# A change to a kernel

A Trainium2 kernel in raw Bass. Each change is traced through the code before it is run; then its result is given, and at the end why.

## The inputs

The reference program's inputs, by name, type and shape:

~~~text
x: float32 [32, 256, 512]
ctx_512: float32 [32, 256, 256]
L0_xattn_Wq: float32 [512, 512]
L0_xattn_bq: float32 [512]
L0_xattn_Wk: float32 [256, 512]
L0_xattn_bk: float32 [512]
L0_xattn_Wv: float32 [256, 512]
L0_xattn_bv: float32 [512]
L0_xattn_gamma: float32 [512]
L0_xattn_beta: float32 [512]
L1_xattn_Wq: float32 [512, 512]
L1_xattn_bq: float32 [512]
L1_xattn_Wk: float32 [256, 512]
L1_xattn_bk: float32 [512]
L1_xattn_Wv: float32 [256, 512]
L1_xattn_bv: float32 [512]
L1_xattn_Wo: float32 [512, 512]
L1_xattn_bo: float32 [512]
~~~

## The kernel

This version passes the check below. Parts that the changes do not touch are left out, as marked.

~~~python
from contextlib import ExitStack
import concourse.bass as bass
from concourse import mybir
F32 = mybir.dt.float32
F32R = mybir.dt.float32r
ALU = mybir.AluOpType
ACT = mybir.ActivationFunctionType
AX_X = mybir.AxisListType.X
P = 128
BANKS = 8
LOWEST = -3.4028235e38
EPS = 1e-6
FRONT = {"xT", "cT", "rb", "y", "s0", "rs", "wc", "pr"}
def tiles(name, n):
    return [(name, k) for k in range(n)]
STEADY = (tiles("xT", 4) + tiles("cT", 2) + tiles("y", 2) + tiles("nT", 4) + tiles("rb", 1) + tiles("s0", 2)
# ... lines 17 to 25 stand in the diff
        if t[0] in ("rb", "rs"):
            bank[t] = (turn + 3) % BANKS
# ... lines 28 to 35 stand in the diff
    return [t for t in order if t[0] in FRONT]
def insert_after(order, tile, extra):
# ... lines 38 to 44 stand in the diff
    def __init__(self, pairs, known, j=None):
        self.pairs, self.known, self.j = pairs, known, j
        self.front = j is not None or known < pairs
        self.back = j is not None or known > 0
        self.parity = known % 2
    def times(self, per, plus):
        return self.known * per + plus if self.j is None else self.j * (2 * per) + (self.known * per + plus)
    def loads(self):
        n = 16 * (self.known // 2 + 1)
        return n if self.j is None else self.j * 16 + n
    def fill(self, tile):
        b = BANK[tile]
        def upto(order, end):
            return sum(1 for t in order[:end] if BANK[t] == b)
        if self.j is None and self.known == 0:
            return upto(FIRST, FIRST.index(tile) + 1)
        order = LAST if self.j is None and self.known == self.pairs else STEADY
        steady = upto(STEADY, len(STEADY))
        return self.times(steady, upto(FIRST, len(FIRST)) - steady + upto(order, order.index(tile) + 1))
def two_cross_attentions(nc, x, ctx, wq0, bq0, wk0, bk0, wv0, bv0, gamma, beta,
                         wq1, bq1, wk1, bk1, wv1, bv1, wo1, bo1, out):
    S, T, D = x.shape
    M, C = ctx.shape[1:]
    PAIRS = S // 2
    KD, KC = D // P, C // P
    J = 2 * T // P
    RT, RM = T // P, M // P
    SCALE = float(D) ** -0.5
    assert (T, M, D, C) == (256, 256, 512, 256) and wq0.shape == (D, D)
# ... lines 74 to 76 left out
    with ExitStack() as whole:
        def sb(name, shape, dt=F32, scope=whole):
            return scope.enter_context(nc.sbuf_tensor(name, shape, dt))
        def pair(name, shape, scope=whole):
            return sb(name + "_hi", shape, F32R, scope), sb(name + "_lo", shape, F32R, scope)
        def sem(name):
            return whole.enter_context(nc.semaphore(name))
        psum = [whole.enter_context(nc.psum_tensor(f"bank{b}", [P, 512], F32)) for b in range(BANKS)]
        ident = sb("ident", [P, P])
        ones_r = sb("ones_r", [P, P], F32R)
        WQK = [pair("wqk0", [P, KD, C]), pair("wqk1", [P, KD, C])]
        WV0 = pair("wv0", [P, KC, D])
# ... lines 89 to 91 left out
        u_b = [sb("u0_b", [P, D]), sb("u1_b", [P, D])]
        bv0_rows = sb("bv0_rows", [P, D], F32R)
# ... lines 94 to 96 left out
        gscale = sb("gscale", [P, KD])
# ... lines 98 to 103 left out
        RS = sb("rs", [P, J * P], F32R)
# ... lines 105 to 117 left out
        with ExitStack() as stage0:
            wq0_sb = sb("wq0_sb", [P, KD, D], scope=stage0)
            wk0_sb = sb("wk0_sb", [P, KC, D], scope=stage0)
            wv0_sb = sb("wv0_sb", [P, KC, D], scope=stage0)
            wqT0 = sb("wqT0", [P, KD, D], scope=stage0)
            wkT0 = sb("wkT0", [P, KD, C], scope=stage0)
            bv0_b = sb("bv0_b", [P, D], scope=stage0)
            bv0_hi = sb("bv0_hi", [P, D], F32R, scope=stage0)
# ... lines 126 to 129 left out
        with ExitStack() as stage1:
            wq1_sb = sb("wq1_sb", [P, KD, D], scope=stage1)
            wqT1 = sb("wqT1", [P, KD, D], scope=stage1)
            wk1_sb = sb("wk1_sb", [P, KC, D], scope=stage1)
            wkT1 = sb("wkT1", [P, KD, C], scope=stage1)
            wv1_sb = sb("wv1_sb", [P, KC, D], scope=stage1)
            wvT1 = sb("wvT1", [P, KD, C], scope=stage1)
            wo1_sb = sb("wo1_sb", [P, KD, D], scope=stage1)
            bo1_b = sb("bo1_b", [P, D], scope=stage1)
            bq0_b = sb("bq0_b", [P, D], scope=stage1)
            bk0_b = sb("bk0_b", [P, D], scope=stage1)
            bq1_b = sb("bq1_b", [P, D], scope=stage1)
            bk1_b = sb("bk1_b", [P, D], scope=stage1)
            betaq = sb("betaq", [P, KD], scope=stage1)
            dots = [sb(f"dots{n}", [P, KD + KC + 1], scope=stage1) for n in range(2)]
        NT = pair("nT", [P, KD, J * P])
        Y1 = pair("y1", [P, KC, J * P])
        PT = pair("pt", [P, 2, RM, T])
        PC = pair("pc", [P, 2, KC, T])
        E1 = sb("e1", [P, 2, RT, M])
        R = sb("r", [P, J, D])
        filled = [sem(f"filled{b}") for b in range(BANKS)]
        emptied = [sem(f"emptied{b}") for b in range(BANKS)]
        x_loaded = [sem("x_even_loaded"), sem("x_odd_loaded")]
# ... lines 154 to 161 stand in the diff
        beta_ready = sem("beta_ready")
        prep_hi = sem("prep_hi")
        hi = {n: sem(f"{n}_hi_ready") for n in ("xT", "cT", "cn", "y", "w", "wc", "nT", "y1", "pt", "pc")}
        cn_lo, w_lo = sem("cn_lo_ready"), sem("w_lo_ready")
        r0_ready, r0s_ready, exp0_ready = sem("r0_ready"), sem("r0s_ready"), sem("exp0_ready")
        mx0_ready, neg0_ready, rinv0_ready = sem("mx0_ready"), sem("neg0_ready"), sem("rinv0_ready")
        bv0_rounded, bv0_zeroed, bv0_ready = sem("bv0_rounded"), sem("bv0_zeroed"), sem("bv0_ready")
        rs_hi_ready = sem("rs_hi_ready")
        stats_ready, mv_ready = sem("stats_ready"), sem("mv_ready")
        var_ready, rstd_ready, n_ready = sem("var_ready"), sem("rstd_ready"), sem("n_ready")
        prod_ready, r1_ready = sem("prod_ready"), sem("r1_ready")
        mx1_ready, top1_ready, neg1_ready, rinv1_ready = (sem("mx1_ready"), sem("top1_ready"),
                                                          sem("neg1_ready"), sem("rinv1_ready"))
        scaled_ready, resid_ready = sem("scaled_ready"), sem("resid_ready")
        block = whole.enter_context(nc.Block())
        def at(tile):
            return psum[BANK[tile]]
        def wait_filled(eng, it, name, k=0):
            eng.wait_ge(filled[BANK[name, k]], it.fill((name, k)))
        def wait_emptied(eng, it, name, k=0):
            eng.wait_ge(emptied[BANK[name, k]], it.fill((name, k)))
        def run(eng, iteration):
            iteration(Iteration(PAIRS, 0))
            with eng.Fori(0, (PAIRS - 2) // 2) as j:
                iteration(Iteration(PAIRS, 1, j))
                iteration(Iteration(PAIRS, 2, j))
            iteration(Iteration(PAIRS, PAIRS - 1))
            iteration(Iteration(PAIRS, PAIRS))
        @block.sync
        def _(sp):
            def known_early(it, value):
                if it.j is not None:
                    sp.compute_val(value)
                return value
            def rows_of(t, start):
# ... lines 197 to 203 stand in the diff
            sp.dma_start(XN[0][:], rows_of(x_rows, 0)).then_inc(x_loaded[0], 16)
            sp.dma_start(ctxn[:], rows_of(ctx_rows, 0)).then_inc(ctx_loaded, 16)
            sp.dma_start(wv0_sb[:], wv0.rearrange("(k p) e -> p k e", p=P)).then_inc(loaded["wv0"], 16)
            for t, v in ((bv0_b, bv0), (gamma_b, gamma), (beta_b, beta), (bo1_b, bo1)):
                sp.dma_start(t[:], v.partition_broadcast(P)).then_inc(rows_in_or_stored, 16)
            sp.dma_start(wq1_sb[:], wq1.rearrange("(k p) e -> p k e", p=P)).then_inc(loaded["wq1"], 16)
            for t, v in ((bq1_b, bq1), (bk1_b, bk1)):
                sp.dma_start(t[:], v.partition_broadcast(P)).then_inc(loaded["rows1"], 16)
            with nc.allow_non_contiguous_dma("two vectors, one element per partition"):
                for t, v in ((gamma_col, gamma), (bv1_col, bv1)):
                    sp.dma_start(t[:], by_partition(v)).then_inc(loaded["cols"], 16)
            sp.dma_start(wk1_sb[:], wk1.rearrange("(k p) e -> p k e", p=P)).then_inc(loaded["wk1"], 16)
            sp.dma_start(wv1_sb[:], wv1.rearrange("(k p) e -> p k e", p=P)).then_inc(loaded["wv1"], 16)
            sp.dma_start(wo1_sb[:], wo1.rearrange("(k p) e -> p k e", p=P)).then_inc(loaded["wo1"], 16)
            def iteration(it):
                more = it.j is not None or it.known < PAIRS - 1
                if more:
                    upcoming = known_early(it, it.times(J * P, J * P))
                    cT_filled = known_early(it, it.fill(("cT", KC - 1)))
                    cn_cut = known_early(it, it.times(1, 1))
                if it.back:
                    finished = known_early(it, it.times(J * P, -J * P))
                    n_made = known_early(it, it.times(J, 0))
                    out_made = [known_early(it, it.fill(("out", j))) for j in range(J)]
                if more:
                    if it.back:
                        sp.wait_ge(n_ready, n_made)
                    sp.dma_start(XN[1 - it.parity][:], rows_of(x_rows, upcoming))\
                        .then_inc(x_loaded[1 - it.parity], 16)
                    sp.wait_ge(filled[BANK["cT", KC - 1]], cT_filled)
                    sp.wait_ge(cn_lo, cn_cut)
                    sp.dma_start(ctxn[:], rows_of(ctx_rows, upcoming)).then_inc(ctx_loaded, 16)
                if it.back:
                    for j in range(J):
                        sp.wait_ge(emptied[BANK["out", j]], out_made[j])
                    sp.dma_start(rows_of(out_rows, finished), R[:]).then_inc(rows_in_or_stored, 16)
            run(sp, iteration)
            sp.wait_ge(rows_in_or_stored, 16 * (ROWS + PAIRS))
        @block.tensor
        def _(pe):
            def begin(it, name, k=0):
# ... lines 245 to 247 left out
                return at((name, k))
            def end(mm, name, k=0):
                mm.then_inc(filled[BANK[name, k]], 1)
            def passes(w, m):
                return ((w[0], m[0]), (w[0], m[1]), (w[1], m[0]))
            def product(dst, terms, last=True, first=True):
                for n, (w, m) in enumerate(terms):
                    mm = pe.matmul(dst, w, m, start=first and n == 0, stop=last and n == len(terms) - 1)
                return mm
            def transposes(it, name, k, blocks):
                dst = begin(it, name, k)
                for n, src in enumerate(blocks):
                    mm = pe.transpose(dst[:, n * P:(n + 1) * P], src, ident[:])
                end(mm, name, k)
            def weight_products(it, L, wqT, wkT):
                for h in range(KD):
                    wait_emptied(pe, it, f"wqT{L}", h)
                for h in range(KC):
                    wait_emptied(pe, it, f"wkT{L}", h)
                for g in range(KD // 2):
                    dst = begin(it, f"wqk{L}", g)
                    for h in range(2):
                        k = 2 * g + h
                        mm = product(dst[:, h * C:(h + 1) * C],
                                     [(wqT[:, e, k * P:(k + 1) * P], wkT[:, e, :]) for e in range(KD)])
# ... lines 273 to 301 stand in the diff
                pe.wait_ge(u_ready, 2)
                spread(it, "u1", terms[1])
            def prepare1c(it):
                for g in range(2):
                    wait_emptied(pe, it, "wvT1", g)
                pe.wait_ge(loaded["wo1"], 16)
                pe.wait_ge(loaded["cols"], 16 * 2)
                for c in range(KC):
                    dst = begin(it, "wvo", c)
                    end(product(dst[:, :D], [(wvT1[:, h, c * P:(c + 1) * P], wo1_sb[:, h, :])
                                             for h in range(KD)]), "wvo", c)
                dst = begin(it, "bo1")
                end(product(dst[:, :D], [(bv1_col[:, h:h + 1].to_broadcast([P, P]), wo1_sb[:, h, :])
                                         for h in range(KD)]), "bo1")
            def transpose_inputs(it):
                xn = XN[it.parity]
                pe.wait_ge(x_loaded[it.parity], it.loads())
                for k in range(KD):
                    transposes(it, "xT", k, [xn[:, j, k * P:(k + 1) * P] for j in range(J)])
                pe.wait_ge(ctx_loaded, it.times(16, 16))
                for c in range(KC):
                    transposes(it, "cT", c, [ctxn[:, j, c * P:(c + 1) * P] for j in range(J)])
# ... lines 324 to 327 left out
            def project(it, name, source, wqk, src):
                dst = [begin(it, name, c) for c in range(KC)]
                for k in range(KD):
                    wait_emptied(pe, it, source, k)
                    for c in range(KC):
                        w = [h[:, k, c * P:(c + 1) * P] for h in wqk]
                        mm = product(dst[c][:], passes(w, [h[:, k, :] for h in src]),
                                     first=k == 0, last=k == KD - 1)
                        if k == KD - 1:
                            end(mm, name, c)
# ... lines 338 to 340 left out
            def scores0(it):
# ... lines 342 to 346 left out
                for b in range(2):
                    dst = begin(it, "s0", b)
                    for mt in range(RM):
# ... lines 350 to 355 left out
                        mm = product(part, terms)
                    end(mm, "s0", b)
            def scores1(it):
# ... lines 359 to 361 left out
                for b in range(2):
                    dst = begin(it, "s1", b)
                    for tt in range(RT):
# ... lines 365 to 369 left out
                        mm = product(dst[:, tt * M:(tt + 1) * M], terms)
                    end(mm, "s1", b)
            def weigh(it, name, b, cn, probs):
                dst = begin(it, name, b)
                for ct in range(KC):
# ... lines 375 to 378 left out
                    mm = product(dst[:, ct * T:(ct + 1) * T], terms)
                end(mm, name, b)
# ... lines 381 to 385 left out
            def row_sums(it):
                dst = begin(it, "rs")
                end(product(dst[:], [(ones_r[:], h[:, :, mt, :]) for mt in range(RM) for h in W]), "rs")
# ... lines 389 to 391 left out
            def apply(it, name, source, j, left, right):
# ... lines 393 to 399 left out
                if name == "pr":
                    if j == 0:
                        wait_emptied(pe, it, "rs")
                    terms.append((RS[:, j * P:(j + 1) * P], bv0_rows[:]))
                end(product(dst[:], terms), name, j)
            def iteration(it):
                begin_it = it.j is None and it.known == 0
                if begin_it:
                    prepare0(it)
                if it.front:
                    transpose_inputs(it)
                    project(it, "y", "xT", WQK[0], XT)
                if begin_it:
                    prepare1a(it)
                if it.back:
                    transpose_n(it)
                if it.front:
                    spread_r0(it)
                    scores0(it)
                if begin_it:
                    prepare1b(it)
                if it.back:
                    project(it, "y1", "nT", WQK[1], NT)
                if it.front:
# ... lines 424 to 431 stand in the diff
                    if begin_it:
                        pe.wait_ge(wv0_ready, 1)
                        pe.wait_ge(bv0_ready, 3)
                    apply(it, "pr", "wc", 0, WC, WV0)
                    apply(it, "pr", "wc", 1, WC, WV0)
                if it.back:
                    transpose_probs(it, 0)
                    transpose_probs(it, 1)
                for b in range(2):
                    if it.front:
                        apply(it, "pr", "wc", 2 + b, WC, WV0)
# ... lines 443 to 452 stand in the diff
            def round_bank(it, name, k, dst, bias=None, scale=None):
                wait_filled(act, it, name, k)
                if bias is not None:
                    i = act.activation(dst, at((name, k))[:], ACT.Identity, bias=bias)
                elif scale is not None:
                    i = act.activation(dst, at((name, k))[:], ACT.Copy, scale=scale)
                else:
                    i = act.activation(dst, at((name, k))[:], ACT.Copy)
                i.then_inc(hi[name] if name in hi else prep_hi, 1)
            def prep_copy(it, name, k, dst, scale=1.0):
                wait_filled(act, it, name, k)
                src = at((name, k))[:, 0:dst.free_size()] if len(dst.shape) == 2 else at((name, k))[:]
                act.activation(dst, src, ACT.Copy, scale=scale).then_inc(emptied[BANK[name, k]], 1)
            def two(t, g):
                return t[:, 2 * g:2 * g + 2, :].rearrange("p k c -> p (k c)")
            def round_weights(it, L, k, scale):
                g, h = divmod(k, 2)
                wait_filled(act, it, f"wqk{L}", g)
                act.activation(WQK[L][0][:, k, :], at((f"wqk{L}", g))[:, h * C:(h + 1) * C], ACT.Copy,
                               scale=scale).then_inc(prep_hi, 1)
            def prepare0(it):
                for e in range(KD):
# ... lines 475 to 480 stand in the diff
                act.activation(bv0_hi[:], bv0_b[:], ACT.Copy).then_inc(bv0_rounded, 1)
                act.wait_ge(bv0_rounded, 1)
                act.wait_ge(bv0_zeroed, 1)
# ... lines 484 to 504 stand in the diff
            def softmax0(it):
                for b in range(2):
                    act.wait_ge(neg0_ready, it.times(2, b + 1))
                    for mt in range(RM):
                        q = b * RM + mt
                        e = act.activation(E0[:, b, mt, :], E0[:, b, mt, :], ACT.Exp,
                                           bias=neg0[:, q:q + 1], accum_out=sum0[:, q:q + 1])
                    e.then_inc(exp0_ready, 1)
                for b in range(2):
                    act.wait_ge(rinv0_ready, it.times(2, b + 1))
                    for mt in range(RM):
                        q = b * RM + mt
                        act.activation(W[0][:, b, mt, :], E0[:, b, mt, :], ACT.Copy,
                                       scale=rinv0[:, q:q + 1]).then_inc(hi["w"], 1)
            def softmax1(it):
                for b in range(2):
                    act.wait_ge(neg1_ready, it.times(2, b - 1))
                    for tt in range(RT):
                        q = b * RT + tt
                        e = act.activation(E1[:, b, tt, :], at(("s1", b))[:, tt * M:(tt + 1) * M], ACT.Exp,
                                           bias=neg1[:, q:q + 1], accum_out=sum1[:, q:q + 1])
# ... lines 526 to 533 left out
            def iteration(it):
                begin_it = it.j is None and it.known == 0
                if begin_it:
                    prepare0(it)
                if it.front:
                    for k in range(KD):
                        round_bank(it, "xT", k, XT[0][:, k, :])
                    for c in range(KC):
                        round_bank(it, "cT", c, CT[it.parity][0][:, c, :])
                    act.wait_ge(ctx_loaded, it.times(16, 16))
                    act.activation(CN[it.parity][0][:], ctxn[:], ACT.Copy).then_inc(hi["cn"], 1)
                    for c in range(KC):
                        round_bank(it, "y", c, Y[0][:, c, :], bias=ccol[0][:, c:c + 1])
                if begin_it:
                    prepare1a(it)
                if it.back:
                    for k in range(KD):
                        round_bank(it, "nT", k, NT[0][:, k, :])
                if it.front:
                    prep_copy(it, "rb", 0, RB[:])
                if it.back:
                    row_terms(it, (0, 1))
# ... lines 556 to 561 stand in the diff
                    for c in range(KC):
                        round_bank(it, "y1", c, Y1[0][:, c, :], bias=ccol[1][:, c:c + 1])
                if it.front:
                    for b in range(2):
                        round_bank(it, "wc", b, halves(WC[0], b))
                    wait_filled(act, it, "rs")
                    act.activation(RS[:], at(("rs", 0))[:], ACT.Copy).then_inc(rs_hi_ready, 1)
                if begin_it:
                    prepare1c(it)
                if it.back:
                    softmax1(it)
                    for b in range(2):
                        round_bank(it, "pt", b, halves(PT[0], b))
                    for b in range(2):
                        round_bank(it, "pc", b, halves(PC[0], b))
            run(act, iteration)
        @block.vector
        def _(dve):
            rounded = {"prep": 0, "dots": 0}
            def low(it, name, k, dst, high, bias=None, scale=None, per=0, back=0):
                dve.wait_ge(hi[name], it.times(per, k + 1 - back * per))
                src = at((name, k))[:]
                if bias is not None:
                    i = dve.scalar_tensor_tensor(dst, src, bias, high.bitcast(F32), ALU.add, ALU.subtract)
                else:
                    i = dve.tensor_tensor(dst, src, high.bitcast(F32), ALU.subtract)
                i.then_inc(emptied[BANK[name, k]], 1)
            def low_weights(it, name, k, parts, bank_parts, scales):
                rounded["prep"] += len(parts)
                dve.wait_ge(prep_hi, rounded["prep"])
                for (high, lo), src, scale in zip(parts, bank_parts, scales):
                    i = dve.scalar_tensor_tensor(lo, src, scale, high.bitcast(F32), ALU.mult, ALU.subtract)
                i.then_inc(emptied[BANK[name, k]], 1)
            def low_wqk(it, L, scale_of):
                for g in range(KD // 2):
                    bank = at((f"wqk{L}", g))
                    low_weights(it, f"wqk{L}", g, [[h[:, 2 * g + n, :] for h in WQK[L]] for n in range(2)],
                                [bank[:, n * C:(n + 1) * C] for n in range(2)],
                                [scale_of(2 * g + n) for n in range(2)])
            def dot(dst, a, b):
                n = rounded["dots"]
                rounded["dots"] += 1
                if n >= J:
                    dve.wait_ge(dots_ready, n - J + 1)
                i = dve.tensor_tensor_reduce(N[:, n % J, :], a, b, 1.0, 0.0, ALU.mult, ALU.add, dst)
                i.then_inc(dots_ready, 1)
            def dots_done():
                dve.wait_ge(dots_ready, rounded["dots"])
            def wq_bk(L, wq, bk):
                for k in range(KD):
                    dot(dots[L][:, k:k + 1], wq[:, k, :], bk[:])
            def wk_bq(L, wk, bq, bk):
                for c in range(KC):
                    dot(dots[L][:, KD + c:KD + c + 1], wk[:, c, :], bq[:])
                dot(dots[L][:, KD + KC:], bk[:], bq[:])
                dots_done()
                dve.tensor_scalar(ccol[L], dots[L][:, KD:], SCALE, None, ALU.mult).then_inc(c_ready, 1)
            def prepare0(it):
# ... lines 620 to 636 stand in the diff
                dve.tensor_scalar(gscale[:], gamma_col[:], SCALE, None, ALU.mult).then_inc(gscale_ready, 1)
                dve.wait_ge(loaded["wq1"], 16)
                dve.wait_ge(loaded["rows1"], 16 * 2)
                wq_bk(1, wq1_sb, bk1_b)
# ... lines 641 to 646 stand in the diff
                    wait_emptied(dve, it, "wqT1", e)
                    dot(betaq[:, e:e + 1], wqT1[:, e, :], beta_b[:])
                dots_done()
            def prepare1b(it):
# ... lines 651 to 656 stand in the diff
            def prepare1c(it):
                for c in range(KC):
                    low_weights(it, "wvo", c, [[h[:, c, :] for h in WVO]], [at(("wvo", c))[:]], [1.0])
                wait_filled(dve, it, "bo1")
                dve.wait_ge(rows_in_or_stored, 16 * ROWS)
                dve.tensor_tensor(bo1_b[:], at(("bo1", 0))[:, 0:D], bo1_b[:], ALU.add)\
                   .then_inc(emptied[BANK["bo1", 0]], 1)
                wait_emptied(dve, it, "bo1")
                dve.tensor_tensor(beta_b[:], beta_b[:], bo1_b[:], ALU.add).then_inc(beta_ready, 1)
            def row_terms0(it):
                dve.wait_ge(x_loaded[it.parity], it.loads())
                if it.j is None and it.known == 0:
                    wait_emptied(dve, it, "u0")
                for j in range(J):
                    if it.j is not None or it.known or j:
                        dve.wait_ge(r0_ready, it.times(J, j))
                    dve.tensor_tensor_reduce(RB[:], XN[it.parity][:, j, :], u_b[0][:], 1.0, 0.0, ALU.mult,
                                             ALU.add, r0[:, j:j + 1]).then_inc(r0_ready, 1)
                dve.wait_ge(r0_ready, it.times(J, J))
                dve.tensor_scalar(r0s[:], r0[:], ccol[0][:, KC:KC + 1], None, ALU.add).then_inc(r0s_ready, 1)
            def maxima0(it):
                for b in range(2):
                    if b == 0:
                        wait_emptied(dve, it, "rb")
                    wait_filled(dve, it, "s0", b)
                    dve.memset(waited[:, b:b + 1], 0.0)
                    for mt in range(RM):
                        q = b * RM + mt
                        i = dve.tensor_tensor_reduce(E0[:, b, mt, :], at(("s0", b))[:, mt * T:(mt + 1) * T],
# ... lines 686 to 690 left out
                    q = slice(b * RM, (b + 1) * RM)
                    dve.tensor_scalar(neg0[:, q], mx0[:, q], -1.0, None, ALU.mult).then_inc(neg0_ready, 1)
            def maxima1(it):
                s = ccol[1][:, KC:KC + 1]
                dve.wait_ge(r1_ready, it.times(J, 0))
                for b in range(2):
                    wait_filled(dve, it, "s1", b)
                    q = slice(b * RT, (b + 1) * RT)
                    dve.tensor_reduce(mx1[:, q], at(("s1", b))[:].rearrange("p (t m) -> p t m", t=RT), AX_X,
# ... lines 700 to 704 left out
                    dve.scalar_tensor_tensor(neg1[:, q], r1[:, q], s, top1[:, q], ALU.add, ALU.subtract)\
                       .then_inc(neg1_ready, 1)
            def normalise0(it):
                for b in range(2):
                    dve.wait_ge(exp0_ready, it.times(2, b + 1))
                    q = slice(b * RM, (b + 1) * RM)
                    dve.reciprocal(rinv0[:, q], sum0[:, q]).then_inc(rinv0_ready, 1)
                for b in range(2):
                    for mt in range(RM):
                        q = b * RM + mt
                        dve.wait_ge(hi["w"], it.times(2 * RM, q + 1))
                        dve.scalar_tensor_tensor(W[1][:, b, mt, :], E0[:, b, mt, :], rinv0[:, q:q + 1],
                                                 W[0][:, b, mt, :].bitcast(F32), ALU.mult, ALU.subtract)\
                           .then_inc(w_lo, 1)
            def norm_and_output(it):
                xn = XN[it.parity]
                def add(j):
                    wait_filled(dve, it, "pr", j)
                    dve.tensor_tensor(xn[:, j, :], at(("pr", j))[:], xn[:, j, :], ALU.add)\
                       .then_inc(emptied[BANK["pr", j]], 1)
                def statistics(j):
                    wait_emptied(dve, it, "pr", j)
                    dve.bn_stats(stats[:, j, :], xn[:, j, :]).then_inc(stats_ready, 1)
                def aggregate(b):
# ... lines 729 to 731 left out
                    q = slice(b * RT, (b + 1) * RT)
                    dve.tensor_scalar(var_eps[:, q], mv[:, q, 1], EPS, None, ALU.add).then_inc(var_ready, 1)
                def normalise(j):
                    dve.wait_ge(rstd_ready, it.times(2, j // RT + 1))
                    dve.tensor_scalar(N[:, j, :], xn[:, j, :], mv[:, j, 0:1], rstd[:, j:j + 1], ALU.subtract,
                                      ALU.mult).then_inc(n_ready, 1)
                def output(j):
                    wait_filled(dve, it, "out", j)
                    dve.wait_ge(resid_ready, it.times(J, j + 1 - J))
                    dve.scalar_tensor_tensor(R[:, j, :], at(("out", j))[:], rinv1[:, j:j + 1], R[:, j, :],
# ... lines 742 to 790 left out
                return t[:, b].rearrange("p k t -> p (k t)")
            def iteration(it):
                begin_it = it.j is None and it.known == 0
                if begin_it:
                    prepare0(it)
                if it.front:
                    for k in range(KD):
                        low(it, "xT", k, XT[1][:, k, :], XT[0][:, k, :], per=KD)
                    for c in range(KC):
                        low(it, "cT", c, CT[it.parity][1][:, c, :], CT[it.parity][0][:, c, :], per=KC)
                    row_terms0(it)
                    for c in range(KC):
                        low(it, "y", c, Y[1][:, c, :], Y[0][:, c, :], bias=ccol[0][:, c:c + 1], per=KC)
                if begin_it:
                    prepare1a(it)
                if it.back:
                    for k in range(KD):
                        low(it, "nT", k, NT[1][:, k, :], NT[0][:, k, :], per=KD, back=1)
                if it.front:
                    maxima0(it)
                if begin_it:
                    beta_wq1(it)
# ... lines 813 to 818 stand in the diff
                        low(it, "y1", c, Y1[1][:, c, :], Y1[0][:, c, :], bias=ccol[1][:, c:c + 1], per=KC, back=1)
                if it.front:
                    for b in range(2):
                        low(it, "wc", b, halves(WC[1], b), halves(WC[0], b), per=2)
                    dve.wait_ge(rs_hi_ready, it.times(1, 1))
                    q = slice(32, 64)
# ... lines 825 to 842 stand in the diff
            def cut_ctx(it):
                pool.wait_ge(hi["cn"], it.times(1, 1))
                pool.tensor_tensor(CN[it.parity][1][:], ctxn[:], CN[it.parity][0][:].bitcast(F32), ALU.subtract)\
                    .then_inc(cn_lo, 1)
            def rstds(it):
                for b in range(2):
                    pool.wait_ge(var_ready, it.times(2, b + 1))
                    q = slice(b * RT, (b + 1) * RT)
                    pool.tensor_tensor(rstd[:, q], var_eps[:, q], minus_half[:, q], ALU.pow).then_inc(rstd_ready, 1)
            def row_products(it):
                for j in range(J):
                    pool.wait_ge(n_ready, it.times(J, j + 1 - J))
                    if j >= 2:
                        pool.wait_ge(r1_ready, it.times(J, j - 1 - J))
                    pool.tensor_tensor(prod[j % 2][:], N[:, j, :], u_b[1][:], ALU.mult).then_inc(prod_ready, 1)
            def residual(it):
                pool.wait_ge(rows_in_or_stored, it.times(16, 16 * (ROWS - 1)))
                for j in range(J):
                    pool.tensor_tensor(R[:, j, :], N[:, j, :], gamma_b[:], ALU.mult).then_inc(scaled_ready, 1)
                for j in range(J):
                    pool.wait_ge(scaled_ready, it.times(J, j + 1 - J))
                    pool.tensor_tensor(R[:, j, :], R[:, j, :], beta_b[:], ALU.add).then_inc(resid_ready, 1)
# ... lines 865 to 872 left out
            def guarded(it):
                if it.j is None and it.known == 0:
                    iteration(it)
                    wait_emptied(pool, it, "u1")
# ... lines 877 to 898 left out
~~~

## The check

Each version is built for the chip and then run in the instruction-level simulator with its race detector on. The run must end, and the outputs must be finite and agree with the reference within bounds. A version can fail by a data race, a semaphore race, a deadlock, NaN or inf, wrong values, a read of memory that it has not written, or a refusal by the build. The simulator fills memory that was never written with NaN and refuses most reads of bytes that still belong to an earlier tile.

## Change 1, to the kernel above

~~~diff
--- before.py
+++ after.py
@@ -17,9 +17,10 @@
           + tiles("y1", 2) + tiles("wc", 2) + tiles("rs", 1) + tiles("s1", 2) + tiles("pr", 2) + tiles("pt", 2)
           + [("pr", 2), ("pc", 0), ("pr", 3), ("pc", 1)] + tiles("out", 4))
 PREP0 = tiles("wqT0", 4) + tiles("wkT0", 2) + tiles("wqk0", 2) + tiles("u0", 1)
-PREP1A = tiles("wqT1", 4) + tiles("wkT1", 2) + tiles("wvT1", 2)
-PREP1B = tiles("wqk1", 2) + tiles("q1", 1) + tiles("u1", 1)
+PREP1A = tiles("wqT1", 4) + tiles("wkT1", 2)
+PREP1B = tiles("wvT1", 2) + tiles("wqk1", 2) + tiles("q1", 1) + tiles("u1", 1)
 PREP1C = tiles("wvo", 2) + tiles("bo1", 1)
+PREP_BANKS = (7, 0, 1, 2, 3, 4, 5, 6, 7) + (0, 1, 2, 3, 4, 5) + (6, 7, 2, 3, 4, 5) + (6, 7, 3)
 def place_banks():
     bank, turn = {}, 0
     for t in STEADY:
@@ -28,8 +29,7 @@
         else:
             bank[t] = turn % BANKS
             turn += 1
-    for n, t in enumerate(PREP0 + PREP1A + PREP1B + PREP1C):
-        bank[t] = n % BANKS
+    bank.update(zip(PREP0 + PREP1A + PREP1B + PREP1C, PREP_BANKS))
     return bank
 BANK = place_banks()
 def front_only(order):
@@ -38,7 +38,7 @@
     at = order.index(tile) + 1
     return order[:at] + extra + order[at:]
 FIRST = insert_after(insert_after(insert_after(front_only(STEADY), ("y", 1), PREP1A), ("s0", 1), PREP1B),
-                     ("rs", 0), PREP1C)
+                     ("pr", 3), PREP1C)
 FIRST = PREP0 + FIRST
 LAST = [t for t in STEADY if t[0] not in FRONT]
 class Iteration:
@@ -154,8 +154,9 @@
         ctx_loaded = sem("ctx_loaded")
         ROWS = 4
         rows_in_or_stored = sem("rows_in_or_stored")
+        wq0_loaded = [sem(f"wq0_block{k}_loaded") for k in range(KD)]
         loaded = {n: sem(f"{n}_loaded") for n in
-                  ("wq0", "wk0", "wv0", "rows0", "rows1", "cols", "wq1", "wk1", "wv1", "wo1")}
+                  ("wk0", "wv0", "rows0", "rows1", "cols", "wq1", "wk1", "wv1", "wo1")}
         ident_ready, consts_ready, zeroed = sem("ident_ready"), sem("consts_ready"), sem("zeroed")
         wv0_hi, wv0_ready, gscale_ready = sem("wv0_rounded"), sem("wv0_ready"), sem("gscale_ready")
         dots_ready, u_ready, c_ready = sem("dots_ready"), sem("u_ready"), sem("c_ready")
@@ -197,7 +198,8 @@
                 return t[bass.ds(start, J * P), :].rearrange("(j p) d -> p j d", p=P)
             def by_partition(v):
                 return v.rearrange("(k p) -> p k", p=P)
-            sp.dma_start(wq0_sb[:], wq0.rearrange("(k p) e -> p k e", p=P)).then_inc(loaded["wq0"], 16)
+            for k in range(KD):
+                sp.dma_start(wq0_sb[:, k, :], wq0[k * P:(k + 1) * P, :]).then_inc(wq0_loaded[k], 16)
             sp.dma_start(wk0_sb[:], wk0.rearrange("(k p) e -> p k e", p=P)).then_inc(loaded["wk0"], 16)
             for t, v in ((bq0_b, bq0), (bk0_b, bk0)):
                 sp.dma_start(t[:], v.partition_broadcast(P)).then_inc(loaded["rows0"], 16)
@@ -273,29 +275,34 @@
                     end(mm, f"wqk{L}", g)
             def spread(it, name, columns):
                 transposes(it, name, 0, [columns[:, k:k + 1].to_broadcast([P, P]) for k in range(KD)])
+            def transpose_kv(it, name, w, arrived):
+                pe.wait_ge(arrived, 16)
+                for g in range(2):
+                    transposes(it, name, g, [w[:, c, e * P:(e + 1) * P]
+                                             for e in (2 * g, 2 * g + 1) for c in range(KC)])
+            def warm_up():
+                for _ in range(24):
+                    pe.matmul(psum[0][:, 0:P], ones_r[:], ones_r[:], start=True, stop=True)
             def prepare0(it):
                 pe.wait_ge(ident_ready, 2)
-                pe.wait_ge(loaded["wq0"], 16)
-                for e in range(KD):
-                    transposes(it, "wqT0", e, [wq0_sb[:, k, e * P:(e + 1) * P] for k in range(KD)])
-                pe.wait_ge(loaded["wk0"], 16)
-                for g in range(2):
-                    transposes(it, "wkT0", g, [wk0_sb[:, c, e * P:(e + 1) * P]
-                                               for e in (2 * g, 2 * g + 1) for c in range(KC)])
+                for k in range(KD):
+                    pe.wait_ge(wq0_loaded[k], 16)
+                    for e in range(KD):
+                        mm = pe.transpose(at(("wqT0", e))[:, k * P:(k + 1) * P], wq0_sb[:, k, e * P:(e + 1) * P],
+                                          ident[:])
+                        if k == KD - 1:
+                            end(mm, "wqT0", e)
+                transpose_kv(it, "wkT0", wk0_sb, loaded["wk0"])
                 weight_products(it, 0, wqT0, wkT0)
                 pe.wait_ge(u_ready, 1)
                 spread(it, "u0", terms[0])
             def prepare1a(it):
-                for name, t, arrived in (("wqT1", wq1_sb, "wq1"), ("wkT1", wk1_sb, "wk1"), ("wvT1", wv1_sb, "wv1")):
-                    pe.wait_ge(loaded[arrived], 16)
-                    if name == "wqT1":
-                        for e in range(KD):
-                            transposes(it, name, e, [t[:, k, e * P:(e + 1) * P] for k in range(KD)])
-                    else:
-                        for g in range(2):
-                            transposes(it, name, g, [t[:, c, e * P:(e + 1) * P]
-                                                     for e in (2 * g, 2 * g + 1) for c in range(KC)])
+                pe.wait_ge(loaded["wq1"], 16)
+                for e in range(KD):
+                    transposes(it, "wqT1", e, [wq1_sb[:, k, e * P:(e + 1) * P] for k in range(KD)])
+                transpose_kv(it, "wkT1", wk1_sb, loaded["wk1"])
             def prepare1b(it):
+                transpose_kv(it, "wvT1", wv1_sb, loaded["wv1"])
                 weight_products(it, 1, wqT1, wkT1)
                 pe.wait_ge(dots_ready, (KD + KC + 1) + KD + KD)
                 spread(it, "q1", betaq)
@@ -424,8 +431,6 @@
                     weigh0(it, 0)
                     weigh0(it, 1)
                     row_sums(it)
-                if begin_it:
-                    prepare1c(it)
                 if it.back:
                     scores1(it)
                 if it.front:
@@ -443,10 +448,13 @@
                     if it.back:
                         wait_emptied(pe, it, "pt", b)
                         weigh(it, "pc", b, CN[1 - it.parity], PT)
+                if begin_it:
+                    prepare1c(it)
                 if it.back:
                     for j in range(J):
                         apply(it, "out", "pc", j, PC, WVO)
-            pe.wait_ge(consts_ready, 2)
+            pe.wait_ge(consts_ready, 1)
+            warm_up()
             run(pe, iteration)
         @block.scalar
         def _(act):
@@ -475,6 +483,22 @@
                     prep_copy(it, "wqT0", e, wqT0[:, e, :])
                 for g in range(2):
                     prep_copy(it, "wkT0", g, two(wkT0, g))
+                for k in range(KD):
+                    round_weights(it, 0, k, SCALE)
+                prep_copy(it, "u0", 0, u_b[0][:])
+            def prepare1a(it):
+                for e in range(KD):
+                    prep_copy(it, "wqT1", e, wqT1[:, e, :])
+                for g in range(2):
+                    prep_copy(it, "wkT1", g, two(wkT1, g))
+            def prepare1b(it):
+                for g in range(2):
+                    prep_copy(it, "wvT1", g, two(wvT1, g))
+                act.wait_ge(gscale_ready, 1)
+                for k in range(KD):
+                    round_weights(it, 1, k, gscale[:, k:k + 1])
+                prep_copy(it, "u1", 0, u_b[1][:])
+            def cut_v0(it):
                 act.wait_ge(loaded["wv0"], 16)
                 act.activation(WV0[0][:], wv0_sb[:], ACT.Copy).then_inc(wv0_hi, 1)
                 act.wait_ge(rows_in_or_stored, 16 * ROWS)
@@ -484,21 +508,7 @@
                 for row in (0, 32):
                     act.activation(bv0_rows[row:row + 1, :], bv0_hi[row:row + 1, :].bitcast(F32), ACT.Copy)\
                        .then_inc(bv0_ready, 1)
-                for k in range(KD):
-                    round_weights(it, 0, k, SCALE)
-                prep_copy(it, "u0", 0, u_b[0][:])
-            def prepare1a(it):
-                for e in range(KD):
-                    prep_copy(it, "wqT1", e, wqT1[:, e, :])
-                for g in range(2):
-                    prep_copy(it, "wkT1", g, two(wkT1, g))
-                for g in range(2):
-                    prep_copy(it, "wvT1", g, two(wvT1, g))
-            def prepare1b(it):
-                act.wait_ge(gscale_ready, 1)
-                for k in range(KD):
-                    round_weights(it, 1, k, gscale[:, k:k + 1])
-                prep_copy(it, "u1", 0, u_b[1][:])
+                act.wait_ge(bv0_ready, 3)
             def prepare1c(it):
                 for c in range(KC):
                     round_bank(it, "wvo", c, WVO[0][:, c, :])
@@ -556,6 +566,7 @@
                 if it.front:
                     softmax0(it)
                 if begin_it:
+                    cut_v0(it)
                     prepare1b(it)
                 if it.back:
                     row_terms(it, (2, 3))
@@ -620,17 +631,11 @@
                 dve.wait_ge(loaded["rows0"], 16 * 2)
                 dve.wait_ge(loaded["wk0"], 16)
                 wk_bq(0, wk0_sb, bq0_b, bk0_b)
-                dve.wait_ge(loaded["wq0"], 16)
+                for k in range(KD):
+                    dve.wait_ge(wq0_loaded[k], 16)
                 wq_bk(0, wq0_sb, bk0_b)
                 dots_done()
                 dve.tensor_scalar(terms[0][:, :KD], dots[0][:, :KD], SCALE, None, ALU.mult).then_inc(u_ready, 1)
-                dve.wait_ge(bv0_rounded, 1)
-                dve.wait_ge(bv0_zeroed, 1)
-                row = slice(64, 65)
-                dve.tensor_tensor(bv0_rows[row, :], bv0_b[row, :], bv0_hi[row, :].bitcast(F32), ALU.subtract)\
-                   .then_inc(bv0_ready, 1)
-                dve.wait_ge(wv0_hi, 1)
-                dve.tensor_tensor(WV0[1][:], wv0_sb[:], WV0[0][:].bitcast(F32), ALU.subtract).then_inc(wv0_ready, 1)
                 low_wqk(it, 0, lambda k: SCALE)
             def prepare1a(it):
                 dve.wait_ge(loaded["cols"], 16 * 2)
@@ -641,6 +646,16 @@
                 dots_done()
                 dve.wait_ge(gscale_ready, 1)
                 dve.tensor_tensor(terms[1][:, :KD], dots[1][:, :KD], gscale[:], ALU.mult).then_inc(u_ready, 1)
+            def cut_v0(it):
+                dve.wait_ge(bv0_rounded, 1)
+                dve.wait_ge(bv0_zeroed, 1)
+                row = slice(64, 65)
+                dve.tensor_tensor(bv0_rows[row, :], bv0_b[row, :], bv0_hi[row, :].bitcast(F32), ALU.subtract)\
+                   .then_inc(bv0_ready, 1)
+                dve.wait_ge(wv0_hi, 1)
+                dve.tensor_tensor(WV0[1][:], wv0_sb[:], WV0[0][:].bitcast(F32), ALU.subtract).then_inc(wv0_ready, 1)
+                dve.wait_ge(bv0_ready, 3)
+                dve.wait_ge(wv0_ready, 1)
             def beta_wq1(it):
                 dve.wait_ge(rows_in_or_stored, 16 * ROWS)
                 for e in range(KD):
@@ -651,6 +666,7 @@
                 low_wqk(it, 1, lambda k: gscale[:, k:k + 1])
                 wait_filled(dve, it, "q1")
                 dve.tensor_tensor(bq1_b[:], at(("q1", 0))[:], bq1_b[:], ALU.add).then_inc(emptied[BANK["q1", 0]], 1)
+            def column_terms1(it):
                 wait_emptied(dve, it, "q1")
                 dve.wait_ge(loaded["wk1"], 16)
                 wk_bq(1, wk1_sb, bq1_b, bk1_b)
@@ -813,6 +829,7 @@
                 if it.front:
                     normalise0(it)
                 if begin_it:
+                    cut_v0(it)
                     prepare1b(it)
                 if it.back:
                     for c in range(KC):
@@ -825,18 +842,20 @@
                     dve.tensor_tensor(RS[q, :], at(("rs", 0))[q, :], RS[q, :].bitcast(F32), ALU.subtract)\
                        .then_inc(emptied[BANK["rs", 0]], 1)
                 if begin_it:
-                    prepare1c(it)
+                    column_terms1(it)
                 if it.back:
                     maxima1(it)
                 norm_and_output(it)
+                if begin_it:
+                    prepare1c(it)
             run(dve, iteration)
         @block.gpsimd
         def _(pool):
+            pool.memset(ones_r[:].bitcast(F32), 1.0).then_inc(consts_ready, 1)
             pool.memset(ident[:], 0.0).then_inc(ident_ready, 1)
             pool.wait_ge(ident_ready, 1)
             pool.affine_select(out=ident[:], in_=ident[:], compare_op=ALU.not_equal, fill=1.0, base=0,
                                pattern=[[-1, P]], channel_multiplier=1).then_inc(ident_ready, 1)
-            pool.memset(ones_r[:].bitcast(F32), 1.0).then_inc(consts_ready, 1)
             pool.memset(bv0_rows[:].bitcast(F32), 0.0).then_inc(bv0_zeroed, 1)
             pool.memset(minus_half[:], -0.5).then_inc(consts_ready, 1)
             pool.wait_ge(consts_ready, 2)
~~~

### Trace

1. Hunks in order.
   - `PREP1A` loses `wvT1`, `PREP1B` gains it. `PREP_BANKS` replaces `n % BANKS`. `PREP1C` goes after `("pr", 3)`.
   - `wq0` arrives as four DMAs on `wq0_loaded[k]`.
   - PE: `transpose_kv`, `warm_up` on bank 0, block-wise `wqT0` without `begin`, `wvT1` in `prepare1b`, `prepare1c` last, and `consts_ready` awaited at 1.
   - ACT: `cut_v0` leaves `prepare0` and runs after `softmax0`; `wvT1` copies move to `prepare1b`.
   - DVE: `cut_v0` after `normalise0`, new `column_terms1`, `prepare1c` after `norm_and_output`.
   - Pool: the `ones_r` memset comes first.

2. Do the bank numbers and lists fit? Steady placement: xT 0-3, cT 4,5, y 6,7, nT 0-3, rb (12+3)%8=7, s0 4,5, y1 6,7, wc 0,1, rs (18+3)%8=5, s1 2,3, pr0/1 4,5, pt 6,7, pr2 0, pc0 1, pr3 2, pc1 3, out 4-7. `PREP_BANKS` has 9+6+6+3=24 entries for 9, 6, 6 and 3 tiles, so `zip` drops none.

3. Per-bank order in `FIRST`:
   - bank 0: wqT0[1], xT0, wqT1[0], wc0, pr2
   - bank 1: wqT0[2], xT1, wqT1[1], wc1
   - bank 2: wqT0[3], xT2, wqT1[2], wqk1[0], pr3
   - bank 3: wkT0[0], xT3, wqT1[3], wqk1[1], bo1
   - bank 4: wkT0[1], cT0, wkT1[0], s0[0], q1, pr0
   - bank 5: wqk0[0], cT1, wkT1[1], s0[1], u1, rs, pr1
   - bank 6: wqk0[1], y0, wvT1[0], wvo0
   - bank 7: wqT0[0], u0, y1, rb, wvT1[1], wvo1

   PE program order is prepare0, inputs, y, prepare1a, rb, s0, prepare1b, wc, rs, pr0-3, prepare1c. It matches each row. `fill` adds `upto(FIRST, len(FIRST))` for `known` 1, 2 and later, so a middle trip follows the new counts, and the last trip uses `LAST` on the same base.

4. Does skipping `begin` for `wqT0` overwrite a live tile? Its banks 7, 0, 1, 2 each have it as first tile. `end` fires at k=3 only, so `filled` rises once per bank. Each 128-column transpose clears bits, not the other blocks' data, and nothing accumulates across them.

5. Can `warm_up` disturb bank 0? It writes `psum[0][:, 0:P]` 24 times, and wqT0[1] then overwrites those columns. The Trainium skill's TensorE page states that matmuls start and complete in program order. ACT reads bank 0 only after `filled[0]` reaches 1, which comes from the final transpose. Operands are `ones_r`, FP32R in SBUF, legal for PE.

6. Can `consts_ready >= 1` be met by the `minus_half` memset before `ones_r` is written? On Pool the `ones_r` memset stands first, then the `ident` memset. Each Q7 core does its share in order, so neither `ident_ready` 1 nor the later memset completes before every core has finished the first. Pool also waits for `ident_ready` before the rest, so the first increment is the `ones_r` one.

7. wq0 blocks: destination `[128, 512]`, source `wq0[k*P:(k+1)*P, :]` `[128, 512]`. Each block has its own semaphore. PE waits block k before its transposes, and DVE waits all four before `wq_bk(0, ...)`. The removed `"wq0"` key has no printed use left.

8. Prep counts: `prep_hi` from ACT is 4 (WQK0), 4 (WQK1), 2 (WVO). DVE awaits 2, 4, 6, 8, 9, 10 in that order. Dots: 3+4=7, then 11, then `beta_wq1` at 15. PE waits (4+2+1)+4+4=15 before q1, and DVE reaches 15 before `prepare1b`. Consistent.

9. Does `cut_v0` form a cycle? ACT: `wv0_hi`, `bv0_rounded`, rows 0 and 32, then waits for 3. DVE: waits `bv0_rounded`, row 64, WV0 low, then waits 3 and `wv0_ready`. DVE's third increment needs only the earlier ACT step and the Pool zeroing. `normalise0` before it needs ACT `softmax0`, also earlier. PE asks `wv0_ready` and `bv0_ready` 3 before pr0, after `weigh0`. No circle.

10. `prepare1b`: wvT1 in bank 6 needs y0 emptied by DVE, bank 7 needs rb emptied by ACT. wqk1 needs wqT1[2] and [3]. q1 needs s0[0], u1 needs s0[1] and `u_ready` 2 from `prepare1a`. All precede `cut_v0` on ACT and DVE or are independent of it.

11. pr0 in bank 4 waits for q1, emptied in DVE `prepare1b`. pr1 waits rs, pr2 wc0, pr3 wqk1[0], all before `norm_and_output`. wvo in banks 6,7 needs wvT1 copies; bo1 in bank 3 needs wqk1[1]. ACT blocks in `prepare1c` on wvo while PE does pr; no printed pr wait needs ACT further. DVE `normalise` needs Pool `rstds`. `guarded` runs `iteration(it)` before `wait_emptied(pool, it, "u1")`; where `beta_ready` is awaited is left out, and nothing printed puts it ahead of `rstds`.

12. Late `prepare1c` and readiness: WVO reaches PE through `begin` of y0/y1 of the next trip (banks 6,7), before `out`. WQK1 reaches it through pr3 and bo1 on banks 2,3. `column_terms1` writes `ccol[1]` before normalisation, which precedes nT and y1. Its dots use `N` as scratch and end with `dots_done()` before `normalise`.

13. Stage1 space is reused by NT...R. Sizes place R over `bk0_b`, `bq1_b`, `bk1_b`, `betaq`, `dots` if addresses stack. R is made from normalised N, after `column_terms1`. NT over the wq1 weights is written after nT, which PE transposes after `prepare1c`. E1 over `bo1_b` follows s1, later than DVE's beta addition. These close.

14. Stage0 space: `wv0_sb`, `bv0_b` and `bv0_hi` now live until after `softmax0`. If a front tensor written earlier (XT, Y, E0, W) lies over them, the cut reads clobbered bytes. Sizes in KiB: wq0 8, wk0 4, wv0 4, wqT0 8, wkT0 4, bv0_b 2, bv0_hi 2, so wv0 would sit at 12-16 and bv0 at 28-32. Unwaited DMAs into `wq1_sb` imply that something lies between the stages. Lines 126 to 129 are left out, so which tensors reuse this space is not shown. The added waits on `bv0_ready` 3 (ACT, DVE) and `wv0_ready` (DVE) would order later writes of reused bytes, but not earlier ones. This stays open and is the main risk.

15. Weighing: counts, bank orders and cross-engine waits agree on all printed lines. The riskiest printed new access is PE's unguarded `wqT0` writing after `warm_up`, closed by those banks having no earlier tile and by `if k == KD - 1: end(...)`. The unprinted reuse of stage0 could fail the check if it overwrites `wv0_sb` or `bv0_b` before the cut. The forecast is a pass with real doubt.

Verdict before the run: it passes the check (chance of passing: 62 in 100).

### Result

The version passed the check.

## Why change 1 passed

A near version failed with a data race:

~~~text
RaceCondition: Single-core race (core 0)
WRITE(n) without proper synchronization with prior op WRITE(n) which is DVE instruction #101, but this WRITE is only synchronized with DVE instructions through #99.
Prior Instruction I-2290 : DVE TensorScalarPtr wait:S[rstd_ready]>=2 out=[dt.float32@n_set+1536:[[2048, 128], [1, 512]]] in=[dt.float32@x_even_set+1536:[[2048, 128], [1, 512]], dt.float32@mv_set+6:[[8, 128], [1, 1]], dt.float32@rstd_set+3:[[4, 128], [1, 1]]] op0=AluOpType.subtract reverse0=False op1=AluOpType.mult reverse1=False apply_transpose=False is_tensor_scalar_addr=False is_scalar_tensor_tensor=False is_tensor_tensor_scan=False negate_second_output=False  update:S[n_ready]++1
[cut]
~~~

From that version to this one:

~~~diff
--- before.py
+++ after.py
@@ -667,8 +667,9 @@
                 wait_filled(dve, it, "q1")
                 dve.tensor_tensor(bq1_b[:], at(("q1", 0))[:], bq1_b[:], ALU.add).then_inc(emptied[BANK["q1", 0]], 1)
-            def prepare1c(it):
+            def column_terms1(it):
                 wait_emptied(dve, it, "q1")
                 dve.wait_ge(loaded["wk1"], 16)
                 wk_bq(1, wk1_sb, bq1_b, bk1_b)
+            def prepare1c(it):
                 for c in range(KC):
                     low_weights(it, "wvo", c, [[h[:, c, :] for h in WVO]], [at(("wvo", c))[:]], [1.0])
@@ -841,4 +842,6 @@
                     dve.tensor_tensor(RS[q, :], at(("rs", 0))[q, :], RS[q, :].bitcast(F32), ALU.subtract)\
                        .then_inc(emptied[BANK["rs", 0]], 1)
+                if begin_it:
+                    column_terms1(it)
                 if it.back:
                     maxima1(it)
~~~

The easiest break is the scratch buffer of `dot`. It writes its full product into `N[:, n % J, :]`, the buffer that `normalise` fills. The first trip makes 7 + 4 + 4 = 15 dots before `column_terms1`, whose `wk_bq(1, ...)` adds n = 15, 16, 17 in slots 3, 0, 1. Here `column_terms1(it)` runs before `norm_and_output(it)`, and `dots_done()` waits for `dots_ready` 18 before any `normalise` writes N.

In the near version these dots sat in `prepare1c`, after `norm_and_output`. Dot 15 waits only for `dots_ready` 12, which orders it after dot 11 in slot 3, not after `normalise(3)`. The message names that prior write: a subtract/mult to `n_set+1536`, and 3 * 512 = 1536, updating `n_ready`. The second instruction is not named; likely it is dot 15's write to the same slot. Dots 16 and 17 would also put scratch over normalised slots 0 and 1; that effect was not run alone.

The deciding rule comes from the message and the code: two DVE writes of the same bytes need a wait or an explicit drain between them. Splitting off `column_terms1` supplies the wait through `dots_done()`.

On a chip. No chip run of this version is shown, and a pass in the simulator leaves that open.

The trace in hindsight. The forecast was right. Step 12 decided it: "Its dots use `N` as scratch and end with `dots_done()` before `normalise`", the hazard that the near version ran into. Step 12's `begin` waits rest on left-out lines. Step 14 rests on lines 126 to 129, left out, and its remark on what lies between the stages is a guess; the pass settles that the checker found no fault in late use of `wv0_sb` and `bv0_b`. Step 15 ranked the `wqT0` writing as riskiest and gave the N scratch no weight.

To carry over. When preparation work moves across a main phase, find every scratch buffer its helpers write, here `N` inside `dot`, and check that a wait separates those writes from the phase that owns the buffer.
